# A change to a kernel

A Trainium2 kernel in Tile for eight cores. Each change is traced through the code before it is run; then its result is given, and at the end why.

## The inputs

From the reference program:

~~~python
kernel_name = 'mk_xattn_ffn_d1_seqx_r4_9a0e3e'
~~~

The reference program's inputs, by name, type and shape, before any split over the cores:

~~~text
x: bfloat16 [1, 2048, 256]
ctx_512: bfloat16 [1, 1601, 128]
L0_xattn_Wq: bfloat16 [256, 256]
L0_xattn_Wkv: bfloat16 [512, 128]
L0_xattn_Wo: bfloat16 [256, 256]
L0_ffn_kernel_router_DE: bfloat16 [256, 8]
L0_ffn_kernel_gating_EDF: bfloat16 [8, 256, 512]
L0_ffn_kernel_up_EDF: bfloat16 [8, 256, 512]
L0_ffn_kernel_down_EFD: bfloat16 [8, 512, 256]
~~~

## The kernel

This version passes the check below.

~~~python
import contextlib
import numpy as np
import concourse.bass as bass
from concourse import mybir
from concourse.masks import make_identity
from concourse.kernels.custom_comms.mesh import tile_mesh_allgather_device
F32 = mybir.dt.float32
BF = mybir.dt.bfloat16
ACT = mybir.ActivationFunctionType
ALU = mybir.AluOpType
T = 256
DEFER = 16
QB = 64
NB = T // QB
S = 1601
NJ = 12
E = 8
FF = 512
def input_shard_spec():
    return {"x": (None, ("core_a", "core_b", "hbm"), None)}
def _consts():
    c = np.zeros((128, 436), np.float32)
    p = np.arange(128)
    c[:, 0] = (p // 16) % 2 == 0
    c[:, 1] = (p // 16) % 2 == 1
    for h in range(8):
        c[:, 2 + h] = p // 16 == h
        c[:, 18 + 8 + h] = p // 16 == h
    for h in range(16):
        c[h, 34 + h % 2] = 1.0
        a = 164 + (h // 2) * 34 + (h % 2) * 17
        c[h, a:a + 17] = 1.0
    c[:, 36:164] = np.eye(128)
    return c
class _Buf:
    def __init__(self, pool):
        self.pools = pool if isinstance(pool, tuple) else (pool,)
        self.pool, self.users, self.left, self.t = self.pools[0], [], 0, None
class _Op:
    def __init__(self, eng, dur, fn, deps, p, acq, use, t):
        self.eng, self.dur, self.fn, self.p, self.acq, self.use, self.t = eng, dur, fn, p, acq, use, t
        self.deps = [d for d in deps if d is not None]
        self.outs, self.n, self.ready, self.end = [], len(self.deps), t, None
class _Sched:
    LAT = {("PE", "PE"): 0, ("DVE", "DVE"): 127, ("ACT", "ACT"): 30, ("PE", "ACT"): 197, ("PE", "DVE"): 197,
           ("DVE", "PE"): 155, ("ACT", "PE"): 163, ("ACT", "DVE"): 147, ("DVE", "ACT"): 130, ("DVE", "POOL"): 155,
           ("POOL", "DVE"): 70}
    def __init__(self, caps):
        self.caps, self.ops = dict(caps), []
    def op(self, eng, dur, fn, *deps, p=0.0, acq=None, use=(), t=0):
        o = _Op(eng, dur, fn, deps, p, acq, list(use), t)
        for d in o.deps:
            d.outs.append(o)
        for bf in o.use + ([acq] if acq else []):
            bf.users.append(o)
            bf.left += 1
        self.ops.append(o)
        return o
    def run(self):
        free = dict.fromkeys(("PE", "ACT", "DVE", "POOL", "GATHER"), 0)
        wait = {e: [o for o in self.ops if o.eng == e and o.n == 0] for e in free}
        now, running, order, todo = 0, [], [], len(self.ops)
        while todo or running:
            for e in free:
                if free[e] > now:
                    continue
                best = None
                for o in wait[e]:
                    if o.ready <= now and (o.acq is None or any(self.caps[q] > 0 for q in o.acq.pools)):
                        if best is None or o.p < best.p:
                            best = o
                if best is None:
                    continue
                wait[e].remove(best)
                if best.acq is not None:
                    best.acq.pool = next(q for q in best.acq.pools if self.caps[q] > 0)
                    self.caps[best.acq.pool] -= 1
                d = best.dur * (1.3 if e == "PE" and now < 6000 else 1)
                best.end = free[e] = now + d
                running.append(best)
                order.append(best)
                todo -= 1
            nxt = [o.end for o in running] + [o.ready for e in free for o in wait[e] if o.ready > now]
            assert nxt, "no operation can start"
            now = min(nxt)
            for o in [o for o in running if o.end <= now]:
                running.remove(o)
                for bf in o.use + ([o.acq] if o.acq else []):
                    bf.left -= 1
                    if bf.left == 0:
                        self.caps[bf.pool] += 1
                for c in o.outs:
                    c.n -= 1
                    c.ready = max(c.ready, o.end + self.LAT.get((o.eng, c.eng), 100))
                    if c.n == 0:
                        wait[c.eng].append(c)
        return order
def kernel(tc, ins, outs):
    nc = tc.nc
    x_d = ins["x"][0]
    z_d = ins["ctx_512"][0]
    wq_d, wkv_d, wo_d = ins["L0_xattn_Wq"], ins["L0_xattn_Wkv"], ins["L0_xattn_Wo"]
    wr_d = ins["L0_ffn_kernel_router_DE"]
    wg_d, wu_d, wd_d = (ins["L0_ffn_kernel_gating_EDF"], ins["L0_ffn_kernel_up_EDF"],
                        ins["L0_ffn_kernel_down_EFD"])
    out_d = outs[0][0]
    const_d = nc.inline_tensor(_consts(), name="kconsts")
    with contextlib.ExitStack() as st:
        cp = st.enter_context(tc.sbuf_pool(name="cp", bufs=1))
        wk = st.enter_context(tc.sbuf_pool(name="wk", bufs=2))
        ptp = st.enter_context(tc.sbuf_pool(name="ptp", bufs=12))
        ps_s = st.enter_context(tc.psum_pool(name="ps_s", bufs=2))
        ps_o = st.enter_context(tc.psum_pool(name="ps_o", bufs=1))
        ps_g = st.enter_context(tc.psum_pool(name="ps_g", bufs=2))
        ps_d = st.enter_context(tc.psum_pool(name="ps_d", bufs=1))
        ET = mybir.EngineType
        ordered = st.enter_context(contextlib.ExitStack())
        ordered.enter_context(tc.manual_schedule(engines={ET.PE, ET.Activation, ET.DVE, ET.Pool}))
        sch = _Sched({"s": 2, "g": 2, "o": 1, "d": 1, "pt": 11})
        cur = [sch]
        def op(*a, **k):
            return cur[0].op(*a, **k)
        cst = cp.tile([128, 436], F32, name="cst")
        x_sb = cp.tile([128, 2, 256], BF, name="x_sb")
        z_sb = cp.tile([128, 13, 128], BF, name="z_sb")
        z64 = cp.tile([128, 128], BF, name="z64")
        wkv_sb = cp.tile([128, 4, 128], BF, name="wkv_sb")
        wq_sb = cp.tile([128, 2, 256], BF, name="wq_sb")
        wo_sb = cp.tile([128, 2, 256], BF, name="wo_sb")
        xr = x_d.rearrange("(t p) d -> p t d", p=128)
        wkvr = wkv_d.rearrange("(o p) l -> p o l", p=128)
        nc.sync.dma_start(out=x_sb[:, 0], in_=xr[:, 0])
        nc.scalar.dma_start(out=wkv_sb[:, 0], in_=wkvr[:, 0])
        nc.sync.dma_start(out=z_sb[:, 0:4, :], in_=z_d[0:512, :].rearrange("(p j) l -> p j l", p=128))
        nc.scalar.dma_start(out=wq_sb[:], in_=wq_d.rearrange("(o p) i -> p o i", p=128))
        nc.sync.dma_start(out=cst[:, 0:36], in_=const_d[:, 0:36])
        nc.sync.dma_start(out=z_sb[:, 4:12, :], in_=z_d[512:1536, :].rearrange("(p j) l -> p j l", p=128))
        nc.sync.dma_start(out=wkv_sb[:, 1:4], in_=wkvr[:, 1:4])
        nc.sync.dma_start(out=x_sb[:, 1], in_=xr[:, 1])
        nc.sync.dma_start(out=z64[0:64, :], in_=z_d[1536:1600, :])
        nc.sync.dma_start(out=z64[64:128, :], in_=z_d[1536:1600, :])
        nc.sync.dma_start(out=z_sb[0:1, 12, :], in_=z_d[1600:1601, :])
        nc.sync.dma_start(out=cst[:, 36:436], in_=const_d[:, 36:436])
        nc.sync.dma_start(out=wo_sb[:], in_=wo_d.rearrange("(o p) i -> p o i", p=128))
        x_res = cp.tile([64, NB, 256], BF, name="x_res")
        nc.sync.dma_start(out=x_res[:], in_=x_d.rearrange("(b p) d -> p b d", p=64))
        wr_b = cp.tile([128, 2, 8], BF, name="wr_b")
        nc.sync.dma_start(out=wr_b[:], in_=wr_d.rearrange("(k p) e -> p k e", p=128))
        wg = cp.tile([128, E, 2, FF], BF, name="wg")
        wu = cp.tile([128, E, 2, FF], BF, name="wu")
        wd = cp.tile([128, E, 4, 256], BF, name="wd")
        for e in range(E):
            nc.sync.dma_start(out=wg[:, e], in_=wg_d[e].rearrange("(k p) f -> p k f", p=128))
            nc.sync.dma_start(out=wu[:, e], in_=wu_d[e].rearrange("(k p) f -> p k f", p=128))
            nc.sync.dma_start(out=wd[:, e], in_=wd_d[e].rearrange("(f p) d -> p f d", p=128))
        vcopy = nc.vector.tensor_copy
        acopy = nc.scalar.copy
        def gbuf(shape, dt, name, pool="g"):
            return {"g": ps_g, "o": ps_o, "d": ps_d}[pool].tile(shape, dt, name=name, tag=pool)
        def pe_evac(name, shape, dt, mm, evs, *deps, dur, p, t=0, pool="g", pe_p=None):
            bf = _Buf(pool)
            def go():
                bf.t = gbuf(shape, dt, name, bf.pool)
                mm(bf.t)
            m = op("PE", dur, go, *deps, p=p if pe_p is None else pe_p, acq=bf, t=t)
            return [op(e, d, (lambda f=f: f(bf.t)), m, p=pp, use=[bf]) for e, d, f, pp in evs]
        zz = cp.tile([128, 512], BF, name="zz")
        identb = cp.tile([128, 128], BF, name="identb")
        ident = cst[:, 36:164]
        nhalf = cp.tile([128, 2], F32, name="nhalf")
        onesb = cp.tile([128, 128], BF, name="onesb")
        tb = cp.tile([1, 1], F32, name="tb")
        V = cp.tile([128, NJ, 16, 17], BF, name="V")
        VL = cp.tile([128, 4, 2, 34], BF, name="VL")
        v1r = cp.tile([1, 16, 17], BF, name="v1r")
        Qp = [cp.tile([128, 2, T], BF, name=f"Qp{u}") for u in range(2)]
        Qz = [cp.tile([128, 4, 2, T], BF, name=f"Qz{u}") for u in range(2)]
        wr = cp.tile([128, 2, 8], F32, name="wr")
        o_zz = op("DVE", 280, lambda: nc.vector.memset(zz[:], 0.0), p=-9)
        op("ACT", 1400, lambda: nc.scalar.activation(tb[:], zz[0:1, 0:1], ACT.Exp), o_zz, p=-9, t=1400)
        o_id = op("POOL", 1700, lambda: make_identity(nc, identb[:]), p=-9)
        o_c = op("POOL", 170, lambda: (nc.gpsimd.memset(nhalf[:], -0.5), nc.gpsimd.memset(onesb[:], 1.0)), p=-8)
        o_qz0 = op("DVE", 1080, lambda: nc.vector.memset(Qz[0][:], 0.0), p=-8)
        def warm(n):
            dum = ps_d.tile([128, 512], F32, name="dum", tag="d")
            for _ in range(n):
                nc.tensor.matmul(dum[:], zz[:, 0:128], zz[:])
        op("PE", 1330, lambda: warm(5), o_zz, p=-9)
        xn = cp.tile([128, 2, 256], BF, name="xn")
        def ln1(t, arr, p):
            st1 = cp.tile([128, 6], F32, name=f"st1{t}")
            mv1 = cp.tile([128, 2], F32, name=f"mv1{t}")
            ve1 = cp.tile([128, 1], F32, name=f"ve1{t}")
            rs1 = cp.tile([128, 1], F32, name=f"rs1{t}")
            def f():
                nc.vector.bn_stats(st1[:], x_sb[:, t, :])
                nc.vector.bn_aggr(mv1[:], st1[:])
                nc.vector.tensor_scalar(ve1[:], mv1[:, 1:2], 1e-5, None, ALU.add)
            a = op("DVE", 740, f, p=p, t=arr)
            b = op("POOL", 505, lambda: nc.gpsimd.tensor_tensor(rs1[:], ve1[:], nhalf[:, 0:1], ALU.pow), a, o_c, p=-5)
            return op("DVE", 256, lambda: nc.vector.tensor_scalar(
                xn[:, t, :], x_sb[:, t, :], mv1[:, 0:1], rs1[:], ALU.subtract, ALU.mult), b, p=p)
        wkvT = cp.tile([128, 512], BF, name="wkvT")
        wqT = cp.tile([128, 2, 256], BF, name="wqT")
        zT = cp.tile([128, 13 * 128], BF, name="zT")
        zT1 = cp.tile([128, 1], BF, name="zT1")
        KT = [cp.tile([128, 13 * 128], BF, name=f"KT{u}") for u in range(2)]
        K1 = [cp.tile([128, 1], F32, name=f"K1{u}") for u in range(2)]
        xnT = cp.tile([128, 2, 256], BF, name="xnT")
        def tr4(src, n):
            def mm(ps):
                for i in range(n):
                    nc.tensor.transpose(ps[:, i * 128:(i + 1) * 128], src(i), identb[:])
            return mm
        ANY = ("g", "d", "o")
        def ztrans(c, eng, p, t):
            cp_ = acopy if eng == "ACT" else vcopy
            return pe_evac("pz", [128, 512], BF, tr4(lambda i: z_sb[:, 4 * c + i, :], 4),
                           [(eng, 478 if eng == "ACT" else 331, lambda ps: cp_(zT[:, c * 512:(c + 1) * 512], ps[:]), p)],
                           o_id, dur=264, p=p, pool=ANY, t=t)[0]
        def kproj(u, c, eng, p, *deps):
            cp_ = acopy if eng == "ACT" else vcopy
            def mm(ps):
                nc.tensor.matmul(ps[:], wkvT[:, u * 128:(u + 1) * 128], zT[:, c * 512:(c + 1) * 512])
            return pe_evac("pk", [128, 512], F32, mm,
                           [(eng, 478 if eng == "ACT" else 598, lambda ps: cp_(KT[u][:, c * 512:(c + 1) * 512], ps[:]), p)],
                           *deps, dur=263, p=p, pool=ANY)[0]
        def vproj(j0, p, *deps):
            def mm(ps):
                for i in range(2):
                    nc.tensor.matmul(ps[:, i, :], zT[:, (j0 + i) * 128:(j0 + i + 1) * 128], wkvT[:, 256:512])
            return pe_evac("pv", [128, 2, 256], F32, mm,
                           [("DVE", 598, lambda ps: vcopy(V[:, j0:j0 + 2, :, 0:16],
                                                          ps[:].rearrange("p i (h d) -> p i h d", d=16)), p)],
                           *deps, dur=263, p=p, pool=ANY)[0]
        def xtrans(t, p, *deps):
            def mm(ps):
                for k in range(2):
                    nc.tensor.transpose(ps[:, k, :], xn[:, t, k * 128:(k + 1) * 128], identb[:])
            return pe_evac("px", [128, 2, 128], BF, mm,
                           [("DVE", 198, lambda ps: vcopy(xnT[:, :, t * 128:(t + 1) * 128], ps[:]), p)],
                           *deps, dur=132, p=p, pool=ANY)[0]
        o_qz1 = op("POOL", 1735, lambda: nc.gpsimd.memset(Qz[1][:], 0.0), p=3)
        def qproj(u, t, p, *deps):
            ts = slice(t * 128, (t + 1) * 128)
            def mm(ps):
                for k in range(2):
                    nc.tensor.matmul(ps[:], wqT[:, k, u * 128:(u + 1) * 128], xnT[:, k, ts],
                                     start=(k == 0), stop=(k == 1))
            def ev(ps):
                for par in range(2):
                    nc.vector.tensor_scalar(Qp[u][:, par, ts], ps[:], cst[:, par:par + 1], None, ALU.mult)
            q = pe_evac("pqq", [128, 128], F32, mm, [("DVE", 516, ev, p)], *deps, dur=132, p=p, pool=ANY)[0]
            def z():
                for g in range(4):
                    rs = slice(32 * g, 32 * g + 32)
                    nc.gpsimd.tensor_copy(Qz[u][rs, g, :, ts], Qp[u][rs, :, ts])
            return q, op("POOL", 1344, z, q, o_qz1 if u else o_qz0, p=t)
        J = -7.0
        o_xn0 = ln1(0, 2200, J)
        o_wk0 = pe_evac("pw", [128, 128], BF, tr4(lambda i: wkv_sb[:, 0, :], 1),
                        [("ACT", 158, lambda ps: acopy(wkvT[:, 0:128], ps[:]), J)], o_id, dur=66, p=J, pool=ANY, t=2720)[0]
        o_z = [ztrans(0, "ACT", J, 3200)]
        o_xt0 = xtrans(0, J, o_xn0)
        def wq_mm(ps):
            for k in range(2):
                for o in range(2):
                    nc.tensor.transpose(ps[:, k, o * 128:(o + 1) * 128], wq_sb[:, o, k * 128:(k + 1) * 128], identb[:])
        o_wq = pe_evac("pq", [128, 2, 256], BF, wq_mm, [("DVE", 331, lambda ps: vcopy(wqT[:], ps[:]), J)],
                       o_id, dur=264, p=J, pool=ANY, t=3650)[0]
        o_k = {(0, 0): kproj(0, 0, "ACT", J, o_wk0, o_z[0])}
        o_q = {(0, 0): qproj(0, 0, J, o_wq, o_xt0)}
        o_z.append(ztrans(1, "ACT", J + 1, 4700))
        jp = iter(range(1, 100))
        def nj():
            return 1 + next(jp) * 0.01
        o_k[0, 1] = kproj(0, 1, "DVE", J + 1, o_wk0, o_z[1])
        o_wkr = pe_evac("pwr", [128, 384], BF, tr4(lambda i: wkv_sb[:, i + 1, :], 3),
                        [("DVE", 265, lambda ps: vcopy(wkvT[:, 128:512], ps[:]), nj())], o_id, dur=198, p=nj(), pool=ANY, t=5150)[0]
        o_z.append(ztrans(2, "DVE", nj(), 4700))
        o_k[0, 2] = kproj(0, 2, "DVE", nj(), o_wk0, o_z[2])
        o_q[1, 0] = qproj(1, 0, nj(), o_wq, o_xt0)
        o_k[1, 0] = kproj(1, 0, "DVE", nj(), o_wkr, o_z[0])
        o_v = {}
        o_v[0] = vproj(0, nj(), o_wkr, o_z[0])
        o_v[2] = vproj(2, nj(), o_wkr, o_z[0])
        o_k[1, 1] = kproj(1, 1, "DVE", nj(), o_wkr, o_z[1])
        o_v[4] = vproj(4, nj(), o_wkr, o_z[1])
        o_v[6] = vproj(6, nj(), o_wkr, o_z[1])
        o_k[1, 2] = kproj(1, 2, "DVE", nj(), o_wkr, o_z[2])
        o_v[8] = vproj(8, nj(), o_wkr, o_z[2])
        o_v[10] = vproj(10, nj(), o_wkr, o_z[2])
        o_vm = op("POOL", 848, lambda: nc.gpsimd.memset(V[:, :, :, 16:17], 1.0), p=1)
        def vlm():
            nc.gpsimd.memset(VL[:], 0.0)
            nc.gpsimd.memset(VL[0:64, :, 0, :].rearrange("p g (a c) -> p g a c", a=2)[:, :, :, 16:17], 1.0)
            nc.gpsimd.memset(VL[64:128, :, 1, :].rearrange("p g (a c) -> p g a c", a=2)[:, :, :, 16:17], 1.0)
            nc.gpsimd.memset(v1r[:], 1.0)
        o_vl = op("POOL", 600, vlm, p=2)
        o_wr = op("POOL", 136, lambda: nc.gpsimd.tensor_copy(wr[:], wr_b[:]), p=4, t=8200)
        woT = cp.tile([128, 2, 256], BF, name="woT")
        o_wo = []
        for o in range(2):
            wops = [cp.tile([128, 8, 16], BF, name=f"wop{o}{par}") for par in range(2)]
            def wcp(o=o, wops=wops):
                for par in range(2):
                    nc.gpsimd.tensor_copy(
                        wops[par][:], wo_sb[:, o, :].rearrange("p (r a d) -> p r a d", a=2, d=16)[:, :, par, :])
            c = op("POOL", 460, wcp, p=5, t=7700)
            def womm(ps, wops=wops):
                for par in range(2):
                    nc.tensor.transpose(ps[:, par, :], wops[par][:].rearrange("p r d -> p (r d)"), identb[:])
            o_wo.append(pe_evac("pw2", [128, 2, 128], BF, womm,
                                [("DVE", 198, lambda ps, o=o: vcopy(woT[:, :, o * 128:(o + 1) * 128], ps[:]), 3)],
                                c, o_id, dur=132, p=3)[0])
        V1 = cp.tile([16, 272], BF, name="V1")
        P1 = cp.tile([16, NB, 2, QB], BF, name="P1")
        kbs = [cp.tile([128, 16], BF, name=f"kb{u}") for u in range(2)]
        def lt_mm(ps):
            nc.tensor.transpose(ps[:, 0:128], z64[:], identb[:])
            nc.tensor.transpose(ps[:, 128:129], z_sb[0:1, 12, :], identb[0:1, 0:1])
        def lt_ev(ps):
            vcopy(zT[:, 1536:1664], ps[:, 0:128])
            vcopy(zT1[:], ps[:, 128:129])
        o_lt = pe_evac("pz3", [128, 256], BF, lt_mm, [("DVE", 200, lt_ev, nj())], o_id, dur=176, p=nj(), t=6300)[0]
        o_lk = []
        for u in range(2):
            def lk_mm(ps, u=u):
                nc.tensor.matmul(ps[:, 0:64], wkvT[:, u * 128:(u + 1) * 128], zT[:, 1536:1600])
                nc.tensor.matmul(ps[:, 64:65], wkvT[:, u * 128:(u + 1) * 128], zT1[:])
            def lk_ev(ps, u=u):
                vcopy(KT[u][:, 1536:1600], ps[:, 0:64])
                vcopy(K1[u][:], ps[:, 64:65])
                nc.vector.tensor_scalar(kbs[u][:], cst[:, 2 + 16 * u:18 + 16 * u], K1[u][:], None, ALU.mult)
            o_lk.append(pe_evac("pk3", [128, 65], F32, lk_mm, [("DVE", 470, lk_ev, nj())], o_lt, o_wkr, dur=70, p=nj())[0])
        def lv_mm(ps):
            nc.tensor.matmul(ps[:], zT[:, 1536:1664], wkvT[:, 256:512])
        def lv_ev(ps):
            for u in range(2):
                sl = slice(64 * u, 64 * u + 64)
                for a in range(2):
                    vcopy(VL[sl, :, u, 17 * a:17 * a + 16],
                          ps[sl, 128 * u:128 * u + 128].rearrange("p (g a d) -> p g a d", a=2, d=16)[:, :, a, :])
        o_lv = pe_evac("pv3", [128, 256], F32, lv_mm, [("DVE", 520, lv_ev, nj())], o_lt, o_wkr, o_vl, dur=131, p=nj())[0]
        o_v1r = pe_evac("pv1", [1, 256], F32, lambda ps: nc.tensor.matmul(ps[:], zT1[:], wkvT[:, 256:512]),
                        [("DVE", 390, lambda ps: vcopy(v1r[:, :, 0:16], ps[:].rearrange("p (h d) -> p h d", d=16)), nj())],
                        o_lt, o_wkr, o_vl, dur=180, p=nj())[0]
        o_v1 = pe_evac("pv1b", [16, 272], F32,
                       lambda ps: nc.tensor.matmul(ps[:], onesb[0:1, 0:16], v1r[:].rearrange("p h d -> p (h d)")),
                       [("DVE", 400, lambda ps: nc.vector.tensor_tensor(V1[:], ps[:], cst[0:16, 164:436], ALU.mult), 3)],
                       o_v1r, o_c, dur=200, p=3)[0]
        o_xt1 = xtrans(1, 3, ln1(1, 5600, 3))
        for u in range(2):
            o_q[u, 1] = qproj(u, 1, 3, o_wq, o_xt1)
        p1 = cp.tile([16, T], F32, name="p1")
        def k1_mm(ps):
            n = 0
            for u in range(2):
                for par in range(2):
                    nc.tensor.matmul(ps[:], kbs[u][:], Qp[u][:, par, :], start=(n == 0), stop=(n == 3))
                    n += 1
        o_p1e = pe_evac("ps1", [16, 256], F32, k1_mm,
                        [("ACT", 264, lambda ps: nc.scalar.activation(p1[:], ps[:], ACT.Exp, scale=0.25), 0)],
                        *o_lk, *[o_q[u, t][0] for u in range(2) for t in range(2)], dur=630, p=3)[0]
        def p1_ev():
            for par in range(2):
                nc.vector.tensor_scalar(P1[:, :, par, :], p1[:].rearrange("p (b q) -> p b q", b=NB),
                                        cst[0:16, 34 + par:35 + par], None, ALU.mult)
        o_p1 = op("DVE", 526, p1_ev, o_p1e, p=3)
        slots = [(b, s) for b in range(NB) for s in range(25)]
        banks = [(k, g) for k in range(25) for g in (0, 2, 1, 3)]
        tiles = [banks[i:i + 2] for i in range(0, 100, 2)]
        N_T = len(tiles)
        def scores(tl, mode, ps):
            for i in range(4):
                for bi, (k, g) in enumerate(tl):
                    b, s = slots[4 * k + i]
                    rows = {32: slice(32 * g, 32 * g + 32), 64: slice(64 * (g // 2), 64 * (g // 2) + 64),
                            128: slice(0, 128)}[mode]
                    r0 = rows.start
                    cols = slice(b * QB, (b + 1) * QB)
                    for u, keys, po in ([(s // 12, slice(s % 12 * 128, s % 12 * 128 + 128), 0)] if s < 24 else
                                        [(0, slice(1536, 1600), 0), (1, slice(1536, 1600), 64)]):
                        rhs = Qp[u][rows, :, cols] if mode == 32 else Qz[u][rows, g, :, cols]
                        nk = keys.stop - keys.start
                        nc.tensor.matmul(ps[po:po + nk, bi, i], KT[u][rows, keys], rhs, tile_position=(r0, po))
        o_exp, b_pt = [], []
        for ti, tl in enumerate(tiles):
            mode = 32 if ti < 4 else (128 if 13 <= ti < 22 else 64)
            bs, bp = _Buf("s"), _Buf("pt")
            deps, left = set(), 0
            for k, g in tl:
                for i in range(4):
                    b, s = slots[4 * k + i]
                    for u in ([s // 12] if s < 24 else [0, 1]):
                        q = o_q[u, b // 2]
                        deps |= {q[0] if mode == 32 else q[1], o_k[u, s % 12 // 4] if s < 24 else o_lk[u]}
                    left += s == 24
            def go(tl=tl, mode=mode, bs=bs):
                bs.t = ps_s.tile([128, 2, 4, 2, 64], F32, name="ps", tag="s")
                scores(tl, mode, bs.t)
            so = op("PE", (528 if mode == 128 else 373) + 55 * left, go, *deps, p=0 + ti * 0.001, acq=bs)
            def ex(bs=bs, bp=bp):
                bp.t = ptp.tile([128, 2, 4, 128], BF, name="ptile")
                nc.scalar.activation(bp.t[:].rearrange("p a b c -> p (a b c)"),
                                     bs.t[:].rearrange("p a b c d -> p (a b c d)"), ACT.Exp, scale=0.25)
            o_exp.append(op("ACT", 904, ex, so, p=2 + ti * 0.001, acq=bp, use=[bs]))
            b_pt.append(bp)
        o_bufs = [_Buf("o") for _ in range(NB)]
        o_av = {b: [] for b in range(NB)}
        for ti, tl in enumerate(tiles):
            per = {}
            for bi, (k, g) in enumerate(tl):
                for i in range(4):
                    b, s = slots[4 * k + i]
                    per.setdefault(b, []).append((s, g, bi, i))
            for b, items in per.items():
                deps = {o_exp[ti], o_vm}
                for s, g, bi, i in items:
                    deps.add(o_lv if s == 24 else o_v[s % 12 // 2 * 2])
                first = not o_av[b]
                def go(b=b, items=items, ti=ti, first=first):
                    if first:
                        o_bufs[b].t = ps_o.tile([128, 8, 34], F32, name="o_ps", tag="o")
                    o = o_bufs[b].t
                    for s, g, bi, i in items:
                        pslot = b_pt[ti].t[:, bi, i, :]
                        if s < 24:
                            u, j = divmod(s, 12)
                            pr = 4 * u + g
                            nc.tensor.matmul(o[:, pr, :], pslot,
                                             V[:, j, 2 * pr:2 * pr + 2, :].rearrange("p a c -> p (a c)"),
                                             start=first, stop=False, skip_group_check=True)
                            first = False
                        else:
                            nc.tensor.matmul(o[:].rearrange("p (u g) c -> p u g c", u=2)[:, :, g, :], pslot,
                                             VL[:, g, :, :], start=False, stop=False, skip_group_check=True)
                o_av[b].append(op("PE", 26 * len(items), go, *deps, *o_av[b][:1], p=20 + ti * 0.01,
                                  acq=o_bufs[b] if first else None,
                                  use=[b_pt[ti]] + ([] if first else [o_bufs[b]])))
        o_tab = op("ACT", 1380, lambda: nc.scalar.activation(tb[:], zz[0:1, 0:1], ACT.Silu), o_exp[-1], p=-2)
        every = [cp.tile([64, 8, 256], BF, name=f"every{b}") for b in range(NB)]
        unsafe = cp.tile([64, 2], BF, name="unsafe")
        unsafes = cp.tile([64, 8, 2], BF, name="unsafes")
        bad = cp.tile([1, 1], F32, name="bad")
        badi = cp.tile([1, 1], mybir.dt.int32, name="badi")
        rall = cp.tile([128, NB, 8], F32, name="rall")
        rcl = cp.tile([128, NB * 8], F32, name="rcl")
        rok = cp.tile([128, NB * 8], BF, name="rok")
        nok = cp.tile([64, 1], F32, name="nok")
        C = -3.0
        def chain(b, o_in=None):
            last = b == NB - 1
            t_ = {}
            def wt(name, shape, dt, bufs=2):
                if name not in t_:
                    t_[name] = wk.tile(shape, dt, name=name, bufs=bufs)
                return t_[name]
            def fin_o():
                nc.tensor.matmul(o_bufs[b].t[:].rearrange("p r c -> p (r c)"), P1[:, b].rearrange("p a q -> p (a q)"),
                                 V1[:], start=False, stop=True, skip_group_check=True)
            x = o_in or op("PE", 248, fin_o, *o_av[b], o_p1, o_v1, p=C, use=[o_bufs[b]])
            def norm():
                r, on, o = rall[:, b], wt("on", [128, 8, 16], F32), o_bufs[b].t
                for a in range(2):
                    sl = slice(64 * a, 64 * a + 64)
                    nc.vector.reciprocal(r[sl, :], o[sl, :, 17 * a + 16])
                for a in range(2):
                    sl = slice(64 * a, 64 * a + 64)
                    nc.vector.tensor_tensor(on[sl, :, :], o[sl, :, 17 * a:17 * a + 16],
                                            r[sl, :].unsqueeze(2).to_broadcast([64, 8, 16]), ALU.mult)
            x = op("DVE", 646, norm, x, p=C, use=[o_bufs[b]])
            if last and o_in is None:
                rf = rall[:].rearrange("p b r -> p (b r)")
                def safe():
                    nc.vector.tensor_scalar(rcl[:], rf, 1e-20, 1e20, ALU.max, ALU.min)
                    nc.vector.tensor_tensor(rok[:], rcl[:], rf, ALU.is_equal)
                def share(ps):
                    nc.vector.tensor_reduce(nok[:], ps[:], mybir.AxisListType.X, ALU.add)
                    nc.vector.tensor_scalar(unsafe[:], nok[:].to_broadcast([64, 2]), -1.0, 128.0 * NB * 8,
                                            ALU.mult, ALU.add)
                    tile_mesh_allgather_device(tc, unsafes[:], unsafe[:], "R p f -> S p R f",
                                               replica_groups=[list(range(8))])
                fl = op("DVE", 330, safe, x, p=4)
                fl = pe_evac("pfl", [64, NB * 8], F32, lambda ps: nc.tensor.matmul(ps[:], onesb[:, 0:64], rok[:]),
                             [("DVE", 330, share, 1)], fl, dur=90, p=1)[0]
                ga = op("GATHER", 6000, lambda: None, fl)
                def count():
                    nc.vector.tensor_reduce(bad[:], unsafes[0:1, :, 0], mybir.AxisListType.X, ALU.max)
                    nc.vector.tensor_scalar(badi[:], bad[:], 1.0, None, ALU.min)
                op("DVE", 350, count, ga, p=8)
            def pt_mm(ps):
                nc.tensor.transpose(ps[:], t_["on"][:].rearrange("p r d -> p (r d)"), ident)
            def pt_ev(ps):
                oT = wt("oT", [128, 2, 128], BF)
                vcopy(oT[:, 0, :], ps[:])
                nc.vector.tensor_tensor(oT[:, 1, :], ps[:], oT[:, 0, :], ALU.subtract)
            x = pe_evac("pt", [128, 128], F32, pt_mm, [("DVE", 527, pt_ev, C)], x, dur=192, p=C)[0]
            def wo_mm(ps):
                n = 0
                for hl in range(2):
                    for a in range(2):
                        nc.tensor.matmul(ps[:], t_["oT"][:, hl, 64 * a:64 * a + 64], woT[:, a, :],
                                         start=(n == 0), stop=(n == 3))
                        n += 1
            def wo_ev(ps):
                x1 = wt("x1", [64, 256], F32, 4)
                st2, mv2, ve2 = wt("st2", [64, 6], F32), wt("mv2", [64, 2], F32), wt("ve2", [64, 1], F32)
                nc.vector.tensor_tensor(x1[:], ps[:], x_res[:, b, :], ALU.add)
                nc.vector.bn_stats(st2[:], x1[:])
                nc.vector.bn_aggr(mv2[:], st2[:])
                nc.vector.tensor_scalar(ve2[:], mv2[:, 1:2], 1e-5, None, ALU.add)
            x = pe_evac("pw3", [64, 256], F32, wo_mm, [("DVE", 1200, wo_ev, C)], x, *o_wo, dur=633, p=C)[0]
            x = op("POOL", 505, lambda: nc.gpsimd.tensor_tensor(
                wt("rs2", [64, 1], F32)[:], t_["ve2"][:], nhalf[0:64, 0:1], ALU.pow), x, o_c, p=C)
            x = op("DVE", 323, lambda: nc.vector.tensor_scalar(
                wt("xn2", [64, 256], F32)[:], t_["x1"][:], t_["mv2"][:, 0:1], t_["rs2"][:], ALU.subtract, ALU.mult), x, p=C)
            def px_mm(ps):
                for k in range(2):
                    nc.tensor.transpose(ps[:, k, :], t_["xn2"][:, k * 128:(k + 1) * 128], cst[0:64, 36:100])
            x, xb = pe_evac("px2", [128, 2, 64], F32, px_mm,
                            [("DVE", 198, lambda ps: vcopy(wt("xT", [128, 2, 64], F32)[:], ps[:]), C - 0.1),
                             ("DVE", 198, lambda ps: vcopy(wt("xTb", [128, 2, 64], BF, 4)[:], ps[:]), C)],
                            x, dur=132, p=C)
            def pr_mm(ps):
                for k in range(2):
                    nc.tensor.matmul(ps[:], t_["xT"][:, k, :], wr[:, k, :], start=(k == 0), stop=(k == 1))
            def r1(ps):
                nc.vector.max(wt("m8", [64, 8], F32)[:], ps[:])
                nc.vector.tensor_scalar(wt("nm", [64, 1], F32)[:], t_["m8"][:, 0:1], -0.5, None, ALU.mult)
                vcopy(wt("lg", [64, 8], F32)[:], ps[:])
            x = pe_evac("pr", [64, 8], F32, pr_mm, [("DVE", 345, r1, C)], x, o_wr, dur=250, p=C)[0]
            x = op("ACT", 130, lambda: nc.scalar.activation(
                wt("te", [64, 8], F32)[:], t_["lg"][:], ACT.Tanh, scale=0.5, bias=t_["nm"][:]), x, p=-1)
            def r2():
                td, pe, sm, p8 = (wt("td", [64, 8], F32), wt("pe", [64, 8], F32), wt("sm", [64, 1], F32),
                                  wt("p8", [64, 8], F32))
                nc.vector.tensor_scalar(td[:], t_["te"][:], -1.0, 1.0, ALU.mult, ALU.add)
                nc.vector.reciprocal(td[:], td[:])
                nc.vector.scalar_tensor_tensor(pe[:], t_["te"][:], 1.0, td[:], ALU.add, ALU.mult, accum_out=sm[:])
                nc.vector.max(p8[:], pe[:])
                nc.vector.reciprocal(sm[:], sm[:])
                nc.vector.scalar_tensor_tensor(wt("dp", [64, 1], F32)[:], p8[:, 0:1], p8[:, 1:2], sm[:],
                                               ALU.subtract, ALU.mult)
            x = op("DVE", 1059, r2, x, p=C)
            x = op("ACT", 94, lambda: nc.scalar.activation(
                wt("t2", [64, 2], F32)[:, 0:1], t_["dp"][:], ACT.Tanh, scale=0.5), x, p=-1)
            def r3():
                t2, wa, wb, w = t_["t2"], wt("wa", [64, 8], F32), wt("wb", [64, 8], F32), wt("w", [64, 8], BF)
                nc.vector.tensor_scalar(t2[:, 1:2], t2[:, 0:1], -0.5, 0.5, ALU.mult, ALU.add)
                nc.vector.tensor_scalar(wa[:], t_["lg"][:], t_["m8"][:, 0:1], t2[:, 0:1], ALU.is_ge, ALU.mult)
                nc.vector.tensor_scalar(wb[:], t_["lg"][:], t_["m8"][:, 1:2], t2[:, 1:2], ALU.is_ge, ALU.mult)
                nc.vector.scalar_tensor_tensor(w[:], wa[:], 1.0, wb[:], ALU.mult, ALU.add)
            x = op("DVE", 661, r3, x, p=C)
            x = op("DVE" if last else "POOL", 602 if last else 995, lambda: (nc.vector if last else nc.gpsimd).tensor_tensor(
                wt("wdg", [64, 8, 64], BF)[:], identb[0:64, 0:64].unsqueeze(1).to_broadcast([64, 8, 64]),
                t_["w"][:].unsqueeze(2).to_broadcast([64, 8, 64]), ALU.mult), x, p=C)
            def xw_ev(k):
                def f(ps):
                    nc.vector.tensor_tensor(wt("xw", [128, 2, 8, 64], BF, 4)[:, k], ps[:],
                                            t_["xTb"][:, k, :].unsqueeze(1).to_broadcast([128, 8, 64]), ALU.mult)
                return f
            xws = pe_evac("pwb", [128, 8, 64], F32, lambda ps: nc.tensor.matmul(
                ps[:].rearrange("p e t -> p (e t)"), onesb[0:64, :], t_["wdg"][:].rearrange("p e t -> p (e t)")),
                [("DVE", 602, xw_ev(0), C), ("DVE", 602, xw_ev(1), C)], x, xb, dur=263, p=C)
            bd = _Buf("d")
            F = 30 + 5 * b
            o_down = []
            for e0 in range(0, E, 2):
                df, h = b * E + e0 < DEFER, {}
                def mm(t, w, src, e):
                    for f in range(4):
                        for k in range(2):
                            nc.tensor.matmul(t[:, f, :], w[:, e, k, f * 128:(f + 1) * 128], src(k, e),
                                             start=(k == 0), stop=(k == 1))
                def xs(k, e):
                    return t_["xTb"][:, k, :]
                def xws_(k, e):
                    return t_["xw"][:, k, e, :]
                if df:
                    o_gu = []
                    for i in range(2):
                        def gu(t, e=e0 + i):
                            mm(t[:, 0], wg, xs, e)
                            mm(t[:, 1], wu, xws_, e)
                        def keep(t, i=i, h=h):
                            if i == 0 or "gu" not in h:
                                h["gu"] = wk.tile([128, 2, 2, 4, 64], F32, name="gu", bufs=max(1, DEFER // 2))
                            vcopy(h["gu"][:, :, i], t[:])
                        o_gu += pe_evac("pg", [128, 2, 4, 64], F32, gu, [("DVE", 598, keep, 5)], xb, *xws, dur=528,
                                        p=F + 2 + (e0 + i) * 0.01)
                    def act(h=h):
                        nc.scalar.activation(h["gu"][:, 0], h["gu"][:, 0], ACT.Silu)
                    oa = op("ACT", 478, act, *o_gu, o_tab, p=4)
                    eng = "POOL" if e0 % 4 == 2 else "DVE"
                    def prod(h=h, eng=eng):
                        h["h"] = wk.tile([128, 8, 64], BF, name="h", bufs=8)
                        (nc.gpsimd if eng == "POOL" else nc.vector).tensor_tensor(
                            h["h"][:].rearrange("p a q -> p (a q)"),
                            h["gu"][:, 0].rearrange("p i f q -> p (i f q)"),
                            h["gu"][:, 1].rearrange("p i f q -> p (i f q)"), ALU.mult)
                    oh = op(eng, 1362 if eng == "POOL" else 598, prod, oa, p=5)
                else:
                    bg = _Buf("s")
                    def pg(k, i, bg=bg):
                        return bg.t[:, k].rearrange("p a c q -> p (a c) q")[:, 4 * i:4 * i + 4]
                    def gate(e0=e0, bg=bg, pg=pg):
                        bg.t = ps_s.tile([128, 2, 4, 2, 64], F32, name="pg3", tag="s")
                        for i in range(2):
                            mm(pg(0, i), wg, xs, e0 + i)
                    def up(e0=e0, pg=pg):
                        for i in range(2):
                            mm(pg(1, i), wu, xws_, e0 + i)
                    def act(h=h, bg=bg):
                        h["th"] = wk.tile([128, 512], F32, name="th", bufs=2)
                        nc.scalar.activation(h["th"][:], bg.t[:, 0].rearrange("p a c q -> p (a c q)"), ACT.Silu)
                    def prod(h=h, bg=bg):
                        h["h"] = wk.tile([128, 8, 64], BF, name="h", bufs=8)
                        nc.vector.tensor_tensor(h["h"][:].rearrange("p a q -> p (a q)"), h["th"][:],
                                                bg.t[:, 1].rearrange("p a c q -> p (a c q)"), ALU.mult)
                    og = op("PE", 528, gate, xb, o_exp[-1], p=F + 2 + e0 * 0.01, acq=bg)
                    oa = op("ACT", 478, act, og, o_tab, p=3, use=[bg])
                    ou = op("PE", 528, up, oa, *xws, p=F + 1 + e0 * 0.01, use=[bg])
                    oh = op("DVE", 598, prod, ou, p=5, use=[bg])
                def down(e0=e0, h=h):
                    if e0 == 0:
                        bd.t = ps_d.tile([128, 2, 64], F32, name="pd", tag="d")
                    for i in range(2):
                        e = e0 + i
                        for dd in range(2):
                            for f in range(4):
                                nc.tensor.matmul(bd.t[:, dd, :], wd[:, e, f, dd * 128:(dd + 1) * 128],
                                                 h["h"][:, 4 * i + f, :],
                                                 start=(e == 0 and f == 0 and dd == 0), stop=(e == E - 1 and f == 3),
                                                 skip_group_check=True)
                o_down.append(op("PE", 528, down, oh, *o_down[:1], p=F + e0 * 0.01,
                                 acq=bd if e0 == 0 else None, use=[] if e0 == 0 else [bd]))
            x = op("DVE", 198, lambda: vcopy(wt("ds", [128, 2, 64], F32)[:], bd.t[:]), *o_down, p=C + 0.5, use=[bd])
            def pf_mm(ps):
                for dd in range(2):
                    nc.tensor.transpose(ps[:, dd * 128:(dd + 1) * 128], t_["ds"][:, dd, :], ident)
            def pf_ev(ps):
                Y = wt("Y", [64, 256], BF)
                nc.vector.tensor_tensor(Y[:], ps[:], t_["x1"][:], ALU.add)
                tile_mesh_allgather_device(tc, every[b][:], Y[:], "R p f -> S p R f", replica_groups=[list(range(8))])
                nc.sync.dma_start(out=out_d.rearrange("(r b p) d -> b p r d", r=8, p=64)[b], in_=every[b][:])
            pe_evac("pf", [64, 256], F32, pf_mm, [("DVE", 335, pf_ev, C + 0.5)], x, dur=264, p=C + 0.5)
        for b in range(NB):
            chain(b)
        for o in sch.run():
            o.fn()
        ordered.close()
        flag = nc.values_load(badi[0:1, 0:1], min_val=0, max_val=1)
        VS = cp.tile([65, 16, 17], BF, name="VS")
        with tc.If(flag > 0):
            for u in range(2):
                vcopy(KT[u][:, 1600:1601], K1[u][:])
            vcopy(zT[:, 1600:1601], zT1[:])
            pv = gbuf([65, 256], F32, "pvs")
            nc.tensor.matmul(pv[:], zT[:, 1536:1601], wkvT[:, 256:512])
            vcopy(VS[:, :, 0:16], pv[:].rearrange("p (h d) -> p h d", d=16))
            nc.vector.memset(VS[:, :, 16:17], 1.0)
            for b in range(NB):
                cols = slice(b * QB, (b + 1) * QB)
                o = ps_o.tile([128, 8, 34], F32, name="o_ps", tag="o")
                for pr in range(8):
                    u, g = divmod(pr, 4)
                    qs = wk.tile([128, 128], BF, name="qs")
                    vcopy(qs[:].rearrange("p (a q) -> p a q", a=2), Qz[u][:, g, :, cols])
                    m2 = wk.tile([128, 2], F32, name="m2")
                    for c in range(2):
                        n = 1024 if c == 0 else 577
                        ps = ps_s.tile([128, 1024], F32, name="pm", tag="s")
                        for k0 in range(0, n, 512):
                            k1 = min(k0 + 512, n)
                            nc.tensor.matmul(ps[:, k0:k1], qs[:], KT[u][:, c * 1024 + k0:c * 1024 + k1])
                        nc.vector.reduce_max(m2[:, c:c + 1], ps[:, 0:n], mybir.AxisListType.X)
                    m = wk.tile([128, 1], F32, name="m")
                    mh = wk.tile([128, 1], BF, name="mh")
                    ml = wk.tile([128, 1], F32, name="ml")
                    mhf = wk.tile([128, 1], F32, name="mhf")
                    nc.vector.tensor_tensor(m[:], m2[:, 0:1], m2[:, 1:2], ALU.max)
                    vcopy(mh[:], m[:])
                    vcopy(mhf[:], mh[:])
                    nc.vector.tensor_tensor(ml[:], m[:], mhf[:], ALU.subtract)
                    dg = wk.tile([128, 2, 128], BF, name="dg")
                    nc.vector.tensor_scalar(dg[:, 0], ident, mhf[:], -1.0, ALU.mult, ALU.mult)
                    nc.vector.tensor_scalar(dg[:, 1], ident, ml[:], -1.0, ALU.mult, ALU.mult)
                    for js in (range(0, 8), range(8, 13)):
                        ps = ps_s.tile([128, 8, 128], F32, name="pse", tag="s")
                        pt = ptp.tile([128, 8, 128], BF, name="ptile")
                        for i, j in enumerate(js):
                            nk = 128 if j < NJ else 65
                            nc.tensor.matmul(ps[0:nk, i], KT[u][:, j * 128:j * 128 + nk], qs[:], start=True, stop=False)
                            for d in range(2):
                                nc.tensor.matmul(ps[0:nk, i], onesb[:, 0:nk], dg[:, d], start=False, stop=(d == 1))
                        nf = sum(j < NJ for j in js)
                        nc.scalar.activation(pt[:, 0:nf], ps[:, 0:nf], ACT.Exp, scale=0.25)
                        if nf < len(js):
                            nc.scalar.activation(pt[0:65, nf], ps[0:65, nf], ACT.Exp, scale=0.25)
                        for i, j in enumerate(js):
                            vs = V[:, j, 2 * pr:2 * pr + 2, :] if j < NJ else VS[:, 2 * pr:2 * pr + 2, :]
                            nc.tensor.matmul(o[:, pr, :], pt[0:128 if j < NJ else 65, i],
                                             vs.rearrange("p a c -> p (a c)"), start=(pr == 0 and j == 0),
                                             stop=(pr == 7 and j == NJ), skip_group_check=True)
                o_bufs[b].t = o
                cur[0] = _Sched({})
                chain(b, op("DVE", 0, lambda: None))
                for q in cur[0].ops:
                    q.fn()
~~~

## The check

Each version is built for the chip and then run in the instruction-level simulator with its race detector on. The run must end, and the outputs must be finite and agree with the reference within bounds. A version can fail by a data race, a semaphore race, a deadlock, NaN or inf, wrong values, a read of memory that it has not written, or a refusal by the build. The simulator fills memory that was never written with NaN and refuses most reads of bytes that still belong to an earlier tile. Tile gives a tile its slot at its first write; tiles of one tag take their slots in the order in which the code first writes them, while other ready work may be reordered; a deadlock over slots is found when the kernel is built.

## Change 1, to the kernel above

~~~diff
--- before.py
+++ after.py
@@ -32,6 +32,36 @@
         c[h, a:a + 17] = 1.0
     c[:, 36:164] = np.eye(128)
     return c
+_STARTS = [
+    0, 1400, 0, 1700, 280, 435, 3823, 2200, 3318, 3893, 2720, 3002, 3200, 3740, 4304, 4672,
+    3650, 4190, 4475, 5013, 5159, 5687, 6358, 5330, 5870, 7041, 8322, 6203, 6719, 4816, 5356, 5844,
+    6984, 5673, 6203, 9263, 8300, 10116, 10151, 11312, 11112, 11910, 7667, 9518, 7404, 8920, 9046, 10714,
+    9518, 12508, 12008, 13106, 11375, 13704, 2470, 1870, 9127, 8162, 16825, 17154, 7702, 13787, 14302, 15065,
+    15438, 17619, 17886, 15903, 16170, 19265, 19778, 18423, 18872, 19496, 20298, 7582, 8622, 14500, 15973, 16640,
+    17689, 18356, 19027, 18191, 19262, 20371, 20324, 21432, 21843, 6771, 7872, 6401, 6968, 14211, 15104, 9781,
+    10584, 7930, 8776, 8776, 9680, 13417, 14200, 16957, 17816, 11638, 12392, 12392, 13296, 15241, 16008, 17821,
+    18720, 18795, 19624, 19696, 20528, 10584, 11488, 16105, 16912, 21764, 22600, 28193, 28928, 24498, 25312, 25362,
+    26216, 29105, 29832, 27281, 28024, 23504, 24408, 26523, 27120, 20954, 21696, 22780, 23504, 38192, 39096, 35485,
+    36384, 34482, 35480, 43236, 44337, 32544, 33578, 36384, 37288, 42866, 43433, 37288, 38192, 30969, 31640, 33634,
+    34576, 29957, 30736, 31879, 32674, 47560, 48709, 47190, 49613, 45324, 46425, 39606, 40173, 40000, 41077, 50588,
+    53333, 50218, 51951, 53310, 54237, 41148, 41981, 56158, 57511, 55688, 56607, 44854, 45521, 12741, 13033, 16633,
+    13225, 15611, 14581, 17327, 21572, 14019, 14873, 18603, 22340, 21424, 23774, 22292, 25218, 24018, 25026, 28913,
+    30427, 28001, 27809, 31339, 29765, 27089, 28721, 24402, 32814, 26893, 33538, 41518, 37634, 37072, 45594, 35855,
+    38462, 44662, 39414, 33010, 36147, 33394, 47891, 34004, 50858, 50026, 51534, 48362, 49201, 47978, 59274, 55364,
+    58362, 48817, 59994, 59082, 49009, 47329, 22532, 22977, 24210, 24599, 25890, 26720, 28075, 28650, 29633, 29962,
+    30160, 30719, 31166, 32544, 32821, 34482, 34723, 35539, 36709, 37871, 37269, 45886, 46647, 38754, 39479, 50517,
+    51490, 52254, 44134, 45388, 42338, 43133, 52855, 53512, 57834, 46662, 47891, 43506, 44790, 50995, 54205, 57306,
+    41810, 42535, 40270, 41095, 51473, 52150, 54836, 58559, 64402, 67451, 31631, 32076, 33202, 33880, 34752, 35682,
+    37037, 38473, 39282, 40275, 40077, 40898, 41693, 42885, 43731, 45241, 45986, 46802, 48554, 49688, 49086, 54308,
+    55401, 52782, 53607, 56129, 56993, 60962, 56428, 57936, 51726, 52686, 58664, 59242, 61490, 51006, 52088, 53680,
+    54803, 55531, 56197, 63001, 59466, 61721, 58554, 59816, 62449, 63027, 65722, 68182, 72090, 72741, 46414, 47245,
+    48170, 48559, 49393, 50290, 51645, 53284, 55556, 55999, 56795, 57056, 57591, 58415, 58757, 59946, 60414, 61230,
+    62738, 63198, 63800, 60434, 61159, 65194, 66200, 68922, 62210, 62935, 64666, 65602, 69978, 66868, 67593, 68394,
+    69323, 71034, 66250, 66975, 67616, 68380, 71562, 73076, 73429, 74910, 60186, 61075, 62319, 66778, 67121, 67551,
+    74560, 62018, 62649, 63529, 64402, 65757, 66798, 67451, 67786, 67984, 68144, 68978, 69453, 69921, 71110, 71351,
+    72139, 72896, 73958, 73356, 70506, 71231, 75243, 76038, 77164, 76636, 77361, 78220, 79015, 79804, 76038, 76763,
+    77692, 78417, 79276, 69450, 70175, 74715, 75440, 78748, 80529, 80882, 81343,
+]
 class _Buf:
     def __init__(self, pool):
         self.pools = pool if isinstance(pool, tuple) else (pool,)
@@ -40,6 +70,7 @@
     def __init__(self, eng, dur, fn, deps, p, acq, use, t):
         self.eng, self.dur, self.fn, self.p, self.acq, self.use, self.t = eng, dur, fn, p, acq, use, t
         self.deps = [d for d in deps if d is not None]
+        self.mode = 128
         self.outs, self.n, self.ready, self.end = [], len(self.deps), t, None
 class _Sched:
     LAT = {("PE", "PE"): 0, ("DVE", "DVE"): 127, ("ACT", "ACT"): 30, ("PE", "ACT"): 197, ("PE", "DVE"): 197,
@@ -60,6 +91,7 @@
         free = dict.fromkeys(("PE", "ACT", "DVE", "POOL", "GATHER"), 0)
         wait = {e: [o for o in self.ops if o.eng == e and o.n == 0] for e in free}
         now, running, order, todo = 0, [], [], len(self.ops)
+        mode, last = 128, -1000
         while todo or running:
             for e in free:
                 if free[e] > now:
@@ -75,7 +107,12 @@
                 if best.acq is not None:
                     best.acq.pool = next(q for q in best.acq.pools if self.caps[q] > 0)
                     self.caps[best.acq.pool] -= 1
-                d = best.dur * (1.3 if e == "PE" and now < 6000 else 1)
+                d = best.dur
+                if e == "PE":
+                    d = d * 13 // 10 if now < 6000 else d
+                    if best.mode != mode:
+                        d += max(0, 100 - (now - last))
+                    mode, last = best.mode, now + d
                 best.end = free[e] = now + d
                 running.append(best)
                 order.append(best)
@@ -399,7 +436,8 @@
             def go(tl=tl, mode=mode, bs=bs):
                 bs.t = ps_s.tile([128, 2, 4, 2, 64], F32, name="ps", tag="s")
                 scores(tl, mode, bs.t)
-            so = op("PE", (528 if mode == 128 else 373) + 55 * left, go, *deps, p=0 + ti * 0.001, acq=bs)
+            so = op("PE", (528 if mode == 128 else 270) + 50 * left, go, *deps, p=0 + ti * 0.001, acq=bs)
+            so.mode = mode
             def ex(bs=bs, bp=bp):
                 bp.t = ptp.tile([128, 2, 4, 128], BF, name="ptile")
                 nc.scalar.activation(bp.t[:].rearrange("p a b c -> p (a b c)"),
@@ -435,7 +473,7 @@
                         else:
                             nc.tensor.matmul(o[:].rearrange("p (u g) c -> p u g c", u=2)[:, :, g, :], pslot,
                                              VL[:, g, :, :], start=False, stop=False, skip_group_check=True)
-                o_av[b].append(op("PE", 26 * len(items), go, *deps, *o_av[b][:1], p=20 + ti * 0.01,
+                o_av[b].append(op("PE", 24 * len(items), go, *deps, *o_av[b][:1], p=20 + ti * 0.01,
                                   acq=o_bufs[b] if first else None,
                                   use=[b_pt[ti]] + ([] if first else [o_bufs[b]])))
         o_tab = op("ACT", 1380, lambda: nc.scalar.activation(tb[:], zz[0:1, 0:1], ACT.Silu), o_exp[-1], p=-2)
@@ -647,6 +685,9 @@
             pe_evac("pf", [64, 256], F32, pf_mm, [("DVE", 335, pf_ev, C + 0.5)], x, dur=264, p=C + 0.5)
         for b in range(NB):
             chain(b)
+        assert len(_STARTS) == len(sch.ops)
+        for i, o in enumerate(sch.ops):
+            o.p = _STARTS[i] + i * 1e-4
         for o in sch.run():
             o.fn()
         ordered.close()
~~~

### Trace

1. The hunks in order.
 - `_STARTS`: a module list of integers.
 - `_Op.__init__`: `self.mode = 128`; no memory.
 - `_Sched.run`: `mode, last = 128, -1000`, then PE durations get `13 // 10` and a mode-switch penalty. This moves modelled time, hence order.
 - Scores op: duration `270 + 50 * left`, and `so.mode = mode`; its PSUM tag is "s".
 - AV op: `24 * len(items)`; its PSUM tag is "o".
 - After the chains: an assert on lengths, then `o.p = _STARTS[i] + i * 1e-4` for every op. This replaces all priorities and can change the order in which every tile of every tag is made and written.

2. Does the assert hold? `_STARTS` has 27 rows of 16 plus a last row of 11, so 443.
 - Ops before the tiles: 89. The 89th is `o_p1`, value 21843, and the next pair, 6771/7872, is tile 0's scores and exp.
 - Tiles: 50 score ops and 50 exps, so 189.
 - AV: 50, plus one extra for each of the two tiles at k = 6, 12 and 18, where a group of four slots crosses a block. That is 56, so 245. `o_tab` makes 246.
 - Chain head: 21 ops. A deferred chain adds 4 pairs of 7 and 3 at the end: 52. Chain 2 is 21 + 20 + 3 = 44, and chain 3 adds 5: 49. 104 + 44 + 49 = 197.
 - 246 + 197 = 443. The assert passes, and the values line up with their ops.

3. Do the new timing lines break the scheduler? `mode` and `last` are locals of `run`. `last` is not reused in it, and the `last` in `chain` is another scope. `max(0, 100 - (now - last))` is non-negative, so `best.end` stays at or after `now`. Nothing there touches memory.

4. Can the modelled pools jam? Caps are s 2, g 2, o 1, d 1, pt 11, while the pt pool has 12 slots. An op starts only if its buffer is available, and the emitted order follows modelled starts, so every modelled slot wait points back to an op already emitted. The "o" bank goes from block to block: b0's AV values begin at 12741 and `fin_o` is 22532, while b1's first AV (23774) cannot acquire before b0's `norm` has freed the bank. No cycle shows.

5. Does reordering AV or down ops damage accumulation? Every later AV op of a block depends on `*o_av[b][:1]`, the one with `start=first`, and `fin_o` depends on all of them. Every later down depends on `*o_down[:1]`, which holds the only `start`. A `stop` issued before the last down clears no bits: the Trainium skill (PSUM) states that `last_mm` has no observable effect. This holds.

6. Exps emitted after `o_tab`? `o_tab` (47329) depends only on `o_exp[-1]` (value 45521), while other exps carry values such as 51951 and 53333. An `Exp` may therefore follow the Silu. The skill's ScalarE page says a compiler pass puts a load before each activation that needs one, so this costs time only.

7. Which closures depend on the order in which they run? Most tiles in `chain` go through `wt`, which makes a tile once per name whoever calls first. For instance `xw_ev(1)` (37269) before `xw_ev(0)` (37871) is harmless. The deferred pairs do not use `wt`:
 `if i == 0 or "gu" not in h:` / `h["gu"] = wk.tile([128, 2, 2, 4, 64], F32, name="gu", ...)` / `vcopy(h["gu"][:, :, i], t[:])`.
 With i = 0 first, the i = 0 call makes the tile and the i = 1 call finds it. With i = 1 first, the i = 1 call makes tile A and writes A[:, :, 1]. Then the i = 0 call, because of `i == 0`, makes tile B, rebinds `h["gu"]` and writes only B[:, :, 0]. Does i = 1 ever come first?

8. Old priorities: the PE ops had `F + 2 + (e0 + i) * 0.01`, so i = 0 won. New values, chain 0, index 246 on: head 246..266 (22532 to 37269), then pair e0 = 0:
 - 267 PE i=0: 45886; 268 keep i=0: 46647.
 - 269 PE i=1: 38754; 270 keep i=1: 39479.
 - 271 act 50517, 272 prod 51490, 273 down 52254.
 So i = 1 has the lower number on both engines.

9. Does the scheduler really take i = 1 first, since it uses the numbers only as priorities? Both PE ops have the same deps, `xb, *xws`, the same `t`, and the same pool "g", so they become ready together and can acquire together. The scan keeps the smaller `p`, so i = 1 goes first on PE. Its keep becomes ready earlier, and if DVE delays both, 39479 still beats 46647. The reversal is certain on any timing of the model.

10. Follow e0 = 0. `keep(i=1)` makes A and writes A[:, 0:2, 1]. `keep(i=0)` makes B and writes B[:, 0:2, 0]. Then `act` runs `nc.scalar.activation(h["gu"][:, 0], h["gu"][:, 0], ACT.Silu)` on B[:, 0], shape [128, 2, 4, 64]. Its i = 1 half, 4 × 64 fp32 = 1024 bytes per partition, has no writer. `prod` then also reads B[:, 1, 1], equally unwritten. No other line writes `gu`.

11. Middle and last pairs. Chain 0: e0 = 2 has 44134 against 42338, e0 = 4 has 46662 against 43506, e0 = 6 has 41810 against 40270: all reversed. Chain 1: e0 = 0 (54308/52782), e0 = 2 (56428/51726) and e0 = 6 (59466/58554) are reversed; e0 = 4 (51006/53680) is not. Seven of eight pairs lose a half.

12. What lies under the missing half? Chain 0 makes 8 `gu` tiles for 8 slots. On a first round of slots the missing bytes are never written and hold the fill. Chain 1 makes 7 more, and a reused slot still holds bytes of an earlier `gu` tile, which the simulator refuses to have read. Either way the read in `act` is of bytes the tile's owner never wrote.

13. Might a slot deadlock come first? The orphan tiles A have only their single writing copy as accessor, so they release at once. At most eight live tiles remain, and their acts do not wait for later `gu` tiles. The printed lines show no jam there.

14. Weighing: the count, timing, accumulation and table questions close. The reversed `keep` order is certain on every schedule, and its first consequence is ScalarE reading half a `gu` tile that nothing wrote. NaN in the outputs would be only the downstream effect of that read. The forecast is a failure by a read of unwritten tile memory.

Verdict before the run: it reads memory that it has not written, or goes out of bounds (chance of passing: 3 in 100).

### Result

The version read memory that it had not written, or went out of bounds.

~~~text
concourse.bass_interp.WorkerFailure: Worker process crashed during simulation: 1 (exit code 1), 2 (exit code 1), 3 (exit code 1), 4 (exit code 1), 5 (exit code 1), 6 (exit code 1), 7 (exit code 1), 8 (exit code 1)
Worker 1 raised RuntimeError: Attempt to read data for sbuf tensor gu_1481 (id: 168) accessed memory that's partially uninitialized
(The other workers' errors are in this exception's `raised`, and on stderr.)
~~~

## Trying a fix

Steps 7 to 12 found this fault. The message's sbuf tensor `gu_1481` (id 168) is a `gu` tile, and its "partially uninitialized" bytes are the half left in the abandoned tile. A repair makes one tile per pair, whichever `keep` comes first; each pair already has a fresh `h`.

~~~diff
--- before.py
+++ after.py
@@ -623,5 +623,5 @@
                             mm(t[:, 1], wu, xws_, e)
                         def keep(t, i=i, h=h):
-                            if i == 0 or "gu" not in h:
+                            if "gu" not in h:
                                 h["gu"] = wk.tile([128, 2, 2, 4, 64], F32, name="gu", bufs=max(1, DEFER // 2))
                             vcopy(h["gu"][:, :, i], t[:])
~~~

Both copies of a pair now fill one tile before `act` reads it, and blocks 0 and 1 make eight `gu` tiles for eight slots. The eight `h` slots also suffice: block 2's first product (65602) follows all of block 0's downs. Other chain tiles go through `wt` or a dependency. What remains is a slot jam or race from the new order that the early crash hid, which the printed values make unlikely. Chance of passing: 90 in 100.

The patched version passed the check.

The pass confirms that one tile per pair closes the unwritten read, and that the new order brings no slot deadlock or reported race; the patched version was not run on a chip. One sentence above needs mending: the uninitialized bytes are not in the abandoned tile but in the second tile, the one that `act` reads; the copy that should have filled them went to the abandoned tile. The patch cures the fault: it adds no wait, keeps every new priority and gives up none of the change. Since `chain` is called again under `tc.If(flag > 0)`, the same line serves there too. The forecast's eight `gu` tiles count only the main path; that branch makes its own.

## Why change 1 failed

A tile that two closures share has to exist before either writes it, and must not be made again: for instance, whichever runs first makes it, or a dependency keeps its maker first. A fixed index alone gives neither. The rule comes from the code and the message. Before the change, `F + 2 + (e0 + i) * 0.01` on PE, then equal priorities on DVE, kept i = 0 first. On a chip the code settles harm: the i = 1 gate and up results are lost and unrelated bytes enter `ACT.Silu` and the product.

The trace in hindsight. The decision falls in steps 7 to 10, which hold. The counts hold when redone: 443 ops, chain 0 at index 246, seven of eight deferred pairs reversed, 1024 bytes per partition. The failing run settles that the assert holds and that the build finds no slot deadlock, as steps 2, 4 and 13 said, and its message fits the first-round branch of step 12. The patched version's pass agrees with steps 5 and 6: the reordered AV and down ops and a late `Exp` left the values within bounds.

To carry over. When a change replaces the priorities that order deferred closures, look for each closure that creates or rebinds a shared tile by its index, and compare the new numbers of the sibling ops to see which one runs first.
